# A change to a kernel

A Trainium2 kernel in raw Bass. Each change is traced through the code before it is run; then its result is given, and at the end why.

## The inputs

From the reference program:

~~~python
kernel_name = 'mk_seq_preln_d1_jaxref_r8_f338ad'
_drawn_inputs = setup_inputs
def setup_inputs(seed: int=0):
    np.random.seed(seed)
    _w = jnp.asarray
    def _L0_attn_setup():
        import jax, jax.numpy as jnp
        import numpy as np
        B, S, E, H, D = (4, 256, 128, 16, 64)
        def _large_negative_number(dtype):
            return jnp.asarray(-0.7 * jnp.finfo(dtype).max, dtype=dtype)
        key = jax.random.key(seed)
        k1, k2, k3 = jax.random.split(key, 3)
        x = jax.random.normal(k1, (B, S, E), dtype=jnp.float32)
        qkv_w = jax.random.normal(k2, (E, H, 3 * D), dtype=jnp.float32) * (1.0 / np.sqrt(E))
        qkv_b = jnp.zeros((H, 3 * D), dtype=jnp.float32)
        out_w = jax.random.normal(k3, (H, D, E), dtype=jnp.float32) * (1.0 / np.sqrt(H * D))
        out_b = jnp.zeros((E,), dtype=jnp.float32)
        return {'x': x, 'qkv_w': qkv_w, 'qkv_b': qkv_b, 'out_w': out_w, 'out_b': out_b}
    _L0_attn_in = _L0_attn_setup()
    def _L0_ffn_setup():
        import jax, jax.numpy as jnp
        import numpy as np
        TOP_K = 2
        def _ffn(x, gw, uw, dw):
            return jax.nn.silu(x @ gw.T) * (x @ uw.T) @ dw.T
        key = jax.random.key(seed)
        ks = jax.random.split(key, 8)
        w = lambda k, shape: jax.random.normal(k, shape, jnp.float32) * 0.02
        return dict(x=jax.random.normal(ks[0], (4, 256, 128), jnp.float32), gate_w=w(ks[1], (8, 128)), expert_gate=w(ks[2], (8, 352, 128)), expert_up=w(ks[3], (8, 352, 128)), expert_down=w(ks[4], (8, 128, 352)), shared_gate=w(ks[5], (352, 128)), shared_up=w(ks[6], (352, 128)), shared_down=w(ks[7], (128, 352)))
    _L0_ffn_in = _L0_ffn_setup()
    _d = {'L0_attn_x': _L0_attn_in['x'], 'L0_attn_qkv_w': _L0_attn_in['qkv_w'], 'L0_attn_qkv_b': _L0_attn_in['qkv_b'], 'L0_attn_out_w': _L0_attn_in['out_w'], 'L0_attn_out_b': _L0_attn_in['out_b'], 'L0_ffn_gate_w': _L0_ffn_in['gate_w'], 'L0_ffn_expert_gate': _L0_ffn_in['expert_gate'], 'L0_ffn_expert_up': _L0_ffn_in['expert_up'], 'L0_ffn_expert_down': _L0_ffn_in['expert_down'], 'L0_ffn_shared_gate': _L0_ffn_in['shared_gate'], 'L0_ffn_shared_up': _L0_ffn_in['shared_up'], 'L0_ffn_shared_down': _L0_ffn_in['shared_down']}
    _x0 = _d['L0_attn_x']
    _d['L0_attn_x'] = jax.random.normal(jax.random.fold_in(jax.random.key(seed), 1), (1, 2048, 128), dtype=_x0.dtype)
    del _x0
    return _d
def setup_inputs(seed=0):
    import zlib
    import numpy as np
    out = dict(_drawn_inputs(seed))
    spreads = {'L0_attn_qkv_b': (0.0, 0.1), 'L0_attn_out_b': (0.0, 0.1)}
    factors = {'L0_ffn_gate_w': 8.0,
     'L0_ffn_expert_gate': 8.0,
     'L0_ffn_expert_up': 8.0,
     'L0_ffn_expert_down': 8.0,
     'L0_ffn_shared_gate': 5.962,
     'L0_ffn_shared_up': 5.923,
     'L0_ffn_shared_down': 5.963}
    for name, (base, spread) in spreads.items():
        noise = np.random.default_rng([zlib.crc32(name.encode()), seed]).standard_normal(out[name].shape)
        drawn = base * np.exp(spread * noise) if base else spread * noise
        out[name] = jnp.asarray(drawn.astype(out[name].dtype))
    for name, factor in factors.items():
        out[name] = (out[name] * factor).astype(out[name].dtype)
    return out
~~~

## The kernel

This version passes the check below. Parts that the changes do not touch are left out, as marked.

~~~python
from contextlib import ExitStack
import concourse.bass as bass
from concourse import mybir
F32, F32R = mybir.dt.float32, mybir.dt.float32r
F16, BF16, U32 = mybir.dt.float16, mybir.dt.bfloat16, mybir.dt.uint32
ALU, ACT = mybir.AluOpType, mybir.ActivationFunctionType
AX_X = mybir.AxisListType.X
P = 128
T = 2048
BLK = 512
NB = T // BLK
NT = T // P
H, D = 16, 64
PAIRS = H // 2
VW = 2 * D + 1
GROUPS = [(b, p) for b in range(NB) for p in range(2 * (b + 1))]
NG = len(GROUPS)
PRING, STRING, BGRING = 4, 2, 2
LAG = 3
# ... lines 20 to 23 left out
EXPERTS = 8
SHARED = EXPERTS
# ... lines 26 to 29 left out
def spread(units, tasks):
    order, done = [], 0
    for k, unit in enumerate(units):
        order.append(unit)
        upto = -(-len(tasks) * (k + 1) // len(units))
        order += tasks[done:upto]
# ... lines 36 to 42 stand in the diff
        tasks = [("qk", b) for b in range(NB)] + [("v", q) for q in range(4)]
        tasks += [("max", t, c) for t in range(NT) for c in range((t + 4) // 4)]
        cost = {"qk": 1.2, "v": 0.8, "max": 0.6}
        share = [0.55 if GROUPS[n][1] == 2 * GROUPS[n][0] + 1 else 1.0 for n in range(MAX_SLOTS)]
        total = sum(cost[t[0]] for t in tasks)
        room, n = 0.0, -1
        for task in tasks:
            while room < cost[task[0]] / 2:
                n += 1
                room += total * share[n] / sum(share)
            slots[n].append(task)
# ... lines 54 to 61 stand in the diff
            slots[n + 1].append(("att_y", b))
    return slots
def count(slots):
    return sum(map(len, slots))
PROLOGUE = sum((s for s in background(1, False, False)), [])
PROLOGUE = [t for t in PROLOGUE if not t[0].startswith("att")]
# ... lines 68 to 70 left out
TAIL = [("att_t", 3), ("att_y", 3)]
BG_TOTAL = len(PROLOGUE) + N_FIRST + N_LOOP * (PAIRS - 2) + N_LAST + len(TAIL)
assert N_LOOP % BGRING == 0
def bg_base(i, first):
    return len(PROLOGUE) if first else (i - 1) * N_LOOP + (len(PROLOGUE) + N_FIRST)
def bg_bank(k_static):
    return k_static % BGRING
def wait(eng, sem, value):
    if not isinstance(value, int) or value > 0:
        eng.wait_ge(sem, value)
def layer_kernel(nc, x_t, qkv_w, qk_bias_in, v_bias, out_w, out_bias, gate_w_t, ffn_w, out_t):
    ctx = ExitStack()
    with ctx:
        def sb(name, shape, dtype):
            return ctx.enter_context(nc.sbuf_tensor(name, shape, dtype))
        def psum(name, shape, dtype):
            return ctx.enter_context(nc.psum_tensor(name, shape, dtype))
        def sem(name):
            return ctx.enter_context(nc.semaphore(name))
        res = sb("res", [P, T], F32)
        xn = sb("xn", [P, T], F32)
# ... lines 92 to 98 stand in the diff
        v32 = sb("v32", [P, 2, 4, D], F32)
        prob = sb("prob", [P, PRING, 2 * BLK], F32)
        p_hi = sb("p_hi", [P, PRING, 2 * BLK], F16)
        p_lo = sb("p_lo", [P, PRING, 2 * BLK], F16)
        row_max = sb("row_max", [P, NT, NB], F32)
# ... lines 104 to 111 stand in the diff
        w_raw = [sb(f"w_raw{s}", [P, 3 * D], F32) for s in range(2)]
        w_hi = [sb(f"w_hi{s}", [P, 2 * D], F32R) for s in range(2)]
        w_lo = [sb(f"w_lo{s}", [P, 2 * D], F32R) for s in range(2)]
        qk_bias = [sb(f"qk_bias{s}", [P, 1], F32) for s in range(2)]
# ... lines 116 to 127 left out
        gate_w = sb("gate_w", [P, EXPERTS], F32)
        lg = sb("lg", [P, NT, EXPERTS], F32)
        lg_max = sb("lg_max", [P, NT, 1], F32)
        pr = sb("pr", [P, NT, EXPERTS], F32)
# ... lines 132 to 135 left out
        top_w = sb("top_w", [P, NT, 2], F32)
        wsum = sb("wsum", [P, NT, 1], F32)
# ... lines 138 to 144 stand in the diff
        h_lo = sb("h_lo", [P, HRING, BLK], F32R)
        sq = prob[:, 0:2, :].rearrange("p a b -> p (a b)")
        std = prob[:, 2:4, :].rearrange("p a b -> p (a b)")
        pflat = prob[:, :, :].rearrange("p a b -> p (a b)")
# ... lines 149 to 156 stand in the diff
        pv = psum("pv", [P, 2, BLK], F32)
        pv4 = pv[:, :, 0:2 * VW].rearrange("p a (j c) -> p a j c", c=VW)
        mean_bank = [st[:, b // 2, b % 2, :] for b in range(NB)]
        y_bank = [bg[:, 0, :], bg[:, 1, :], pv[:, 0, :], pv[:, 1, :]]
        x_landed, small_landed = sem("x_landed"), sem("small_landed")
        head_w_landed = [sem(f"head_w_landed{s}") for s in range(2)]
        wo_landed, wo_hi_ready, wo_lo_ready = sem("wo_landed"), sem("wo_hi_ready"), sem("wo_lo_ready")
        w_hi_ready, w_lo_ready = sem("w_hi_ready"), sem("w_lo_ready")
        consts, pool_self = sem("consts"), sem("pool_self")
        ones_ready = sem("ones_ready")
        ln_mean, ln_centered, ln_sq, ln_var = sem("ln_mean"), sem("ln_centered"), sem("ln_sq"), sem("ln_var")
        ln_std, ln_rstd, xn_ready = sem("ln_std"), sem("ln_rstd"), sem("xn_ready")
        xn_hi_ready, xn_lo_ready = sem("xn_hi_ready"), sem("xn_lo_ready")
# ... lines 170 to 182 stand in the diff
        w_tok_landed, xw_ready, xw_hi_ready, xw_lo_ready = sem("w_tok_landed"), sem("xw_ready"), sem("xw_hi_ready"), sem("xw_lo_ready")
        e_hi_ready, e_lo_ready = sem("e_hi_ready"), sem("e_lo_ready")
# ... lines 185 to 191 stand in the diff
            if sub_on_pool(n):
                return lo_pool, G_head * pool_per_head + sum(sub_on_pool(k) for k in range(n + 1))
            return lo_dve, G_head * dve_per_head + sum(not sub_on_pool(k) for k in range(n + 1))
        def columns(n):
            b, p = GROUPS[n]
            return (256 if p == 2 * b + 1 else 0), BLK
        def ends_block(n):
            b, p = GROUPS[n]
            return p == 2 * b + 1
        def blk(b):
            return slice(b * BLK, (b + 1) * BLK)
        def tile(t):
            return slice(t * P, (t + 1) * P)
        def max_width(t, c):
            return min(BLK, P * (t + 1) - BLK * c)
        def v_quad(slot, q, lo, hi):
            return v_parts[slot][:, 4 * q:4 * q + 4, lo:hi]
        def pairs(eng, body):
            body(0, True, False)
            with eng.Fori(1, PAIRS - 1) as i:
                body(i, False, False)
            body(PAIRS - 1, False, True)
# ... lines 214 to 222 left out
        def _(sp):
            for b in range(NB):
                sp.dma_start(res[:, blk(b)], x_t[:, blk(b)]).then_inc(x_landed, 16)
            sp.dma_start(obias[:], out_bias).then_inc(small_landed, 16)
            sp.dma_start(gate_w[:], gate_w_t).then_inc(small_landed, 16)
            def head_weights(h, s):
                hs = bass.ds(h, 1)
                sp.dma_start(w_raw[s][:], qkv_w[:, hs, :].rearrange("e h d -> e (h d)")).then_inc(head_w_landed[s], 16)
                sp.dma_start(qk_bias[s][:], qk_bias_in[hs, :, :].rearrange("o p c -> (o p) c")).then_inc(head_w_landed[s], 16)
                sp.dma_start(vb[s][:], v_bias[hs, :].broadcast_to([P, D])).then_inc(head_w_landed[s], 16)
# ... lines 233 to 239 stand in the diff
            head_weights(0, 0)
            head_weights(1, 1)
            dup_and_shift(0, 0, len(PROLOGUE))
            def body(i, first, last):
                base = bg_base(i, first)
                for s in range(2):
                    h = i * 2 + s
                    tasks = sum(background(s, first, last), [])
                    sp.wait_ge(st_ready, h * NG + 1)
                    if s == 0:
                        wait(sp, wo_lo_ready, i)
                        sp.dma_start(wo_raw[:], out_w[bass.ds(i * P, P), :]).then_inc(wo_landed, 16)
# ... lines 252 to 256 left out
            pairs(sp, body)
            def expert_weights(p, s, expert):
                sp.dma_start(e_raw[s][:], ffn_w[bass.ds(expert, 1), :, :].rearrange("o p w -> (o p) w")
                             ).then_inc(e_landed[s], 16)
# ... lines 261 to 267 stand in the diff
                    return
                if not first:
                    sp.wait_ge(xw_ready, p * NB)
                sp.dma_start(w_tok[:], comb_dram[bass.ds(p, 1), :].broadcast_to([P, T])
# ... lines 272 to 274 left out
                sp.wait_ge(e_hi_ready, p + 1)
                sp.wait_ge(e_lo_ready, p + 1)
                expert_weights(p + 2, s, p + 1)
            passes(sp, body)
            for b in range(NB):
                done = (out_copied_act, out_copied_dve)[b % 2]
                sp.wait_ge(done, b // 2 + 1)
                sp.dma_start(out_t[:, blk(b)], xn[:, blk(b)]).then_inc(out_stored, 16)
            sp.wait_ge(out_stored, 16 * NB)
        @block.gpsimd
        def _(pool):
            nc.gpsimd.memset(ones_mean[:], 1.0 / P).then_inc(ones_ready, 1)
            nc.gpsimd.memset(eps[:], EPS).then_inc(consts, 1)
            nc.gpsimd.memset(p_bias[:], P_SCALE_LN).then_inc(consts, 1)
# ... lines 289 to 293 left out
            for i in (ident, ident_bf):
                nc.gpsimd.affine_select(out=i[:], in_=i[:], compare_op=ALU.not_equal, fill=1.0, base=0,
                                        pattern=[[-1, P]], channel_multiplier=1).then_inc(consts, 1)
            nc.gpsimd.affine_select(out=mask_rows[:], in_=mask_rows[:], compare_op=ALU.is_ge, fill=NEG, base=0,
                                    pattern=[[-1, P]], channel_multiplier=1).then_inc(consts, 1)
            nc.gpsimd.affine_select(out=mask_cols[:], in_=mask_cols[:], compare_op=ALU.is_ge, fill=NEG, base=0,
                                    pattern=[[1, P]], channel_multiplier=-1).then_inc(consts, 1)
            for s in range(2):
                nc.gpsimd.memset(v_parts[s][:, :, D:D + 1], 1.0).then_inc(consts, 1)
# ... lines 303 to 315 stand in the diff
                pool.wait_ge(exp_done, G + 1)
                ring = n % PRING
                a = prob[:, ring].rearrange("p (k c) -> p k c", k=2)[:, :, lo:hi]
# ... lines 319 to 335 stand in the diff
                for b in range(NB):
                    act.wait_ge(ln_centered, turn * NB + b + 1)
                    nc.scalar.activation(sq[:, blk(b)], xn[:, blk(b)], ACT.Square).then_inc(ln_sq, 1)
                for b in range(NB):
                    act.wait_ge(ln_var, turn * NB + b + 1)
                    nc.scalar.activation(std[:, blk(b)], y_bank[b], ACT.Sqrt, bias=eps[:]).then_inc(ln_std, 1)
                for b in range(NB):
                    act.wait_ge(xn_ready, turn * NB + b + 1)
                    nc.scalar.copy(xn_hi[:, blk(b)], xn[:, blk(b)]).then_inc(xn_hi_ready, 1)
            def split_head_weights(h, s, landed):
                act.wait_ge(head_w_landed[s], landed)
                nc.scalar.copy(w_hi[s][:], w_raw[s][:, 0:2 * D]).then_inc(w_hi_ready, 1)
# ... lines 348 to 365 stand in the diff
                act.wait_ge(st_ready, G + 1)
                wait(act, p_used, G - PRING + 1)
                src = st[:, n % STRING, :, lo:hi]
                o32 = prob[:, n % PRING].rearrange("p (k c) -> p k c", k=2)[:, :, lo:hi]
# ... lines 370 to 379 stand in the diff
            split_head_weights(1, 1, 48)
            for k, task in enumerate(PROLOGUE):
                background_task(task, k, bg_bank(k), 0, 0)
            def body(i, first, last):
                base, at = bg_base(i, first), bg_base(0 if first else 1, first)
                for s in range(2):
# ... lines 386 to 394 stand in the diff
                            base, at = base + 1, at + 1
                        if n == 10 and not last:
                            split_head_weights(h + 2, s, (i + 2) * 48)
                        if n == 10 and s == 0:
                            act.wait_ge(wo_landed, i * 16 + 16)
# ... lines 400 to 406 stand in the diff
            act.wait_ge(router, 1)
            nc.scalar.activation(pr[:], lg[:], ACT.Exp).then_inc(router_exp, 1)
            for b in range(NB):
                act.wait_ge(comb_t_ready, 1)
                nc.scalar.copy(comb_t[:, blk(b)], mean_bank[b][0:EXPERTS, :]).then_inc(comb_t_copied, 1)
            def expert_hi(p, s, landed):
                act.wait_ge(e_landed[s], landed)
                nc.scalar.copy(e_hi[s][:, 0:3 * FC * P], e_raw[s][:]).then_inc(e_hi_ready, 1)
            def hidden_hi(Q, q):
                act.wait_ge(h_ready, Q + 1)
                wait(act, down_done, Q - HRING + 1)
                nc.scalar.copy(h_hi[:, q % HRING], h32[q % HRING]).then_inc(h_hi_ready, 1)
            expert_hi(0, 1, 16)
            def body(p, s, first, last):
                for q in range(STEPS):
# ... lines 422 to 424 left out
                    if not (first and q == 0):
# ... lines 426 to 428 left out
                    if q == 2:
                        wait(act, down_done, p * STEPS)
                        expert_hi(p + 1, 1 - s, e_count(p, s))
                    if 3 <= q < 3 + NB:
                        b = q - 3
                        act.wait_ge(xw_ready, p * NB + b + 1)
                        nc.scalar.copy(xw_hi[1 - s][:, blk(b)], xw32[:, b % 2]).then_inc(xw_hi_ready, 1)
# ... lines 436 to 439 left out
            for b in (0, 2):
                act.wait_ge(down_done, 8 * STEPS + FC * (b + 1))
                nc.scalar.copy(xn[:, blk(b)], y_bank[b]).then_inc(out_copied_act, 1)
        @block.vector
        def _(dve):
            def layer_norm(turn):
                for b in range(NB):
                    dve.wait_ge(ln_mean, turn * NB + b + 1)
                    nc.vector.tensor_tensor(xn[:, blk(b)], res[:, blk(b)], mean_bank[b], ALU.subtract
                                            ).then_inc(ln_centered, 1)
                for b in range(NB):
                    dve.wait_ge(ln_std, turn * NB + b + 1)
                    nc.vector.reciprocal(std[:, blk(b)], std[:, blk(b)]).then_inc(ln_rstd, 1)
                    dve.wait_ge(ln_rstd, turn * NB + b + 1)
                    nc.vector.tensor_tensor(xn[:, blk(b)], xn[:, blk(b)], std[:, blk(b)], ALU.mult
                                            ).then_inc(xn_ready, 1)
                for b in range(NB):
                    dve.wait_ge(xn_hi_ready, turn * NB + b + 1)
                    nc.vector.tensor_tensor(xn_lo[:, blk(b)], xn[:, blk(b)], xn_hi[:, blk(b)], ALU.subtract
                                            ).then_inc(xn_lo_ready, 1)
            def split_head_weights(h, s):
                dve.wait_ge(w_hi_ready, h + 1)
                nc.vector.tensor_tensor(w_lo[s][:], w_raw[s][:, 0:2 * D], w_hi[s][:], ALU.subtract
                                        ).then_inc(w_lo_ready, 1)
            def background_task(task, k, bank, h, s, maxes, att):
# ... lines 465 to 477 stand in the diff
                    nc.vector.tensor_tensor(v32[:, q % 2], bg[:, bank].rearrange("p (r c) -> p r c", r=4)[:, :, D:P],
                                            vb[s][:].unsqueeze(1).broadcast_to([P, 4, D]), ALU.add
                                            ).then_inc(bg_drained, 1)
                elif task[0] == "max":
                    t, c = task[1:]
                    nc.vector.tensor_reduce(row_max[:, t, c:c + 1], bg[:, bank, 0:max_width(t, c)], AX_X,
                                            ALU.max).then_inc(bg_drained, 1)
                    if (t, c) == (NT - 1, NB - 1):
                        dve.wait_ge(bg_drained, k + 1)
                        nc.vector.tensor_reduce(neg_max[:], row_max[:], AX_X, ALU.max, negate=True
                                                ).then_inc(neg_max_ready, 1)
                elif task[0] == "shift":
# ... lines 490 to 498 stand in the diff
                                            ).then_inc(bg_drained, 1)
            def p_low(h, n):
                G = h * NG + n
# ... lines 502 to 504 left out
                a = prob[:, ring].rearrange("p (k c) -> p k c", k=2)[:, :, lo:hi]
# ... lines 506 to 522 stand in the diff
            layer_norm(0)
            dve.wait_ge(small_landed, 32)
            dve.wait_ge(consts, N_CONST)
            nc.vector.tensor_scalar(res[:], res[:], obias[:, 0:1], None, ALU.add).then_inc(res_ready, 1)
# ... lines 527 to 534 stand in the diff
                    h = i * 2 + s
                    slots = background(s, first, last)
                    for n in range(NG):
                        m = (n - LAG - 1) % NG
                        if ends_block(m) and not (first and s == 0 and m > n):
                            evacuate(h if m < n else h - 1, m, s if m < n else 1 - s)
                        m = (n - 1) % NG
                        units = [None]
                        if not sub_on_pool(m) and not (first and s == 0 and n == 0):
                            units.append((p_low, h if n else h - 1, m))
                        for item in spread(units, slots[n]):
                            if item is None:
                                continue
                            if callable(item[0]):
# ... lines 549 to 554 stand in the diff
                        if n == 10 and s == 0:
                            dve.wait_ge(wo_hi_ready, i + 1)
                            nc.vector.tensor_tensor(wo_lo[:], wo_raw[:], wo_hi[:], ALU.subtract
                                                    ).then_inc(wo_lo_ready, 1)
            pairs(dve, body)
            if not sub_on_pool(NG - 1):
                p_low(H - 1, NG - 1)
            evacuate(H - 1, NG - 1, 1)
            for k, task in zip((BG_TOTAL - 2, BG_TOTAL - 1), TAIL):
                background_task(task, k, bg_bank(k), None, None, None, PAIRS - 1)
# ... lines 565 to 571 left out
            logits = st[:, 0, 0, 0:NT * EXPERTS].rearrange("p (t e) -> p t e", e=EXPERTS)
            nc.vector.tensor_reduce(lg_max[:, :, 0], logits, AX_X, ALU.max).then_inc(router_max, 1)
            dve.wait_ge(router_max, 1)
            own(nc.vector.tensor_tensor(lg[:], logits, lg_max[:].broadcast_to([P, NT, EXPERTS]), ALU.subtract))
            dve.wait_ge(router_exp, 1)
            own(nc.vector.tensor_reduce(pr_sum[:, :, 0], pr[:], AX_X, ALU.add))
            own(nc.vector.reciprocal(pr_sum[:], pr_sum[:]))
            own(nc.vector.tensor_tensor(pr[:], pr[:], pr_sum[:].broadcast_to([P, NT, EXPERTS]), ALU.mult))
# ... lines 580 to 586 left out
            own(nc.vector.scalar_tensor_tensor(out=wsum[:, :, 0], in0=top[:, :, 0], scalar=1e-20, in1=top[:, :, 1],
                                               op0=ALU.add, op1=ALU.add))
            own(nc.vector.reciprocal(wsum[:], wsum[:]))
            own(nc.vector.tensor_tensor(top_w[:], top[:, :, 0:2], wsum[:].broadcast_to([P, NT, 2]), ALU.mult))
            for r in range(2):
                own(nc.vector.tensor_tensor(hot[:, r], iota8[:].broadcast_to([P, NT, EXPERTS]),
                                            top_atf[:, :, r:r + 1].broadcast_to([P, NT, EXPERTS]), ALU.is_equal))
                own(nc.vector.tensor_tensor(hot[:, r], hot[:, r],
                                            top_w[:, :, r:r + 1].broadcast_to([P, NT, EXPERTS]), ALU.mult))
            nc.vector.tensor_tensor(comb[:], hot[:, 0], hot[:, 1], ALU.add).then_inc(comb_ready, 1)
            def expert_lo(p, s):
                dve.wait_ge(e_hi_ready, p + 1)
                nc.vector.tensor_tensor(e_lo[s][:, 0:3 * FC * P], e_raw[s][:], e_hi[s][:, 0:3 * FC * P],
                                        ALU.subtract).then_inc(e_lo_ready, 1)
            def hidden_lo(Q, q):
                dve.wait_ge(h_hi_ready, Q + 1)
                nc.vector.tensor_tensor(h_lo[:, q % HRING], h32[q % HRING], h_hi[:, q % HRING],
                                        ALU.subtract).then_inc(h_lo_ready, 1)
            def weighted_input(p, b):
                if b == 0:
                    dve.wait_ge(w_tok_landed, p * 16 + 16)
                wait(dve, xw_lo_ready, p * NB + b - 1)
                nc.vector.tensor_tensor(xw32[:, b % 2], xn[:, blk(b)], w_tok[:, blk(b)], ALU.mult
                                        ).then_inc(xw_ready, 1)
            def weighted_lo(p, s, b):
                dve.wait_ge(xw_hi_ready, p * NB + b + 1)
                nc.vector.tensor_tensor(xw_lo[s][:, blk(b)], xw32[:, b % 2], xw_hi[s][:, blk(b)], ALU.subtract
                                        ).then_inc(xw_lo_ready, 1)
            expert_lo(0, 1)
            def body(p, s, first, last):
                for q in range(STEPS):
                    Q = p * STEPS + q
                    dve.wait_ge(silu_done, Q + 1)
                    nc.vector.tensor_tensor(h32[q % HRING], silu[q % HRING], st[:, q % 2, 1, :], ALU.mult
                                            ).then_inc(h_ready, 1)
                    if not (first and q == 0):
# ... lines 623 to 633 left out
            for b in (1, 3):
                dve.wait_ge(down_done, 8 * STEPS + FC * (b + 1))
                nc.vector.tensor_copy(xn[:, blk(b)], y_bank[b]).then_inc(out_copied_dve, 1)
        @block.tensor
        def _(pe):
# ... lines 639 to 642 left out
            def layer_norm(turn):
                for b in range(NB):
                    if turn == 0:
                        pe.wait_ge(x_landed, 16 * NB)
                    nc.tensor.matmul(mean_bank[b], ones_mean[:], res[:, blk(b)], start=True, stop=True
                                     ).then_inc(ln_mean, 1)
                for b in range(NB):
                    pe.wait_ge(ln_sq, turn * NB + b + 1)
                    nc.tensor.matmul(y_bank[b], ones_mean[:], sq[:, blk(b)], start=True, stop=True
                                     ).then_inc(ln_var, 1)
            def background_task(task, k, bank, h, s, pair):
                wait(pe, bg_drained, k - BGRING + 1)
                if task[0] == "qk":
                    b = task[1]
                    if b == 0:
                        pe.wait_ge(w_lo_ready, h + 1)
                    mm3(bg[:, bank], w_hi[s][:], w_lo[s][:], xn_hi[:, blk(b)], xn_lo[:, blk(b)], True, True
                        ).then_inc(bg_ready, 1)
                elif task[0] == "v":
                    for r in range(4):
                        mm = nc.tensor.matmul(bg[:, bank, tile(r)], xn[:, tile(4 * task[1] + r)],
                                              w_raw[s][:, D:3 * D], start=True, stop=True)
                    mm.then_inc(bg_ready, 1)
                elif task[0] == "max":
# ... lines 667 to 677 stand in the diff
                    mm.then_inc(bg_ready, 1)
                elif task[0] == "shift":
                    pe.wait_ge(neg_max_ready, h + 1)
# ... lines 681 to 693 stand in the diff
                b, p = GROUPS[n]
                lo, hi = columns(n)
                if k == 0:
                    wait(pe, exp_done, G - STRING + 1)
                if k == 0 and n == 0:
                    pe.wait_ge(shift_landed, h * 16 + 16)
                kt = 2 * p + k
# ... lines 701 to 707 stand in the diff
                    j = kt - 4 * b
                    mm = nc.tensor.matmul(st[:, n % STRING, k, tile(j)], ident_bf[:], mask_cols[:],
# ... lines 710 to 712 left out
            def p_times_v(h, s, n, k):
                b, p = GROUPS[n]
                if k == 0:
                    if n == 0:
                        pe.wait_ge(v_lo_ready, h * 4 + 4)
                    if p == 0:
                        wait(pe, pv_drained, h * NB + b)
                    pe.wait_ge(*lo_sem(h, n))
                kt = 2 * p + k
                for j in range(max(0, kt - 4 * b), 4):
                    out = pv4[:, j // 2, j % 2, :]
                    cols = slice(k * BLK + j * P, k * BLK + (j + 1) * P)
                    nc.tensor.matmul(out, p_hi[:, n % PRING, cols], v_parts[s][:, kt, :],
                                     start=(kt == 0 and j % 2 == 0), stop=False, skip_group_check=True)
                    mm = nc.tensor.matmul(out[:, 0:D + 1], p_lo[:, n % PRING, cols], v_parts[s][:, kt, 0:D + 1],
                                          start=False, stop=(kt == 4 * b + j), skip_group_check=True)
                if k == 1:
                    mm.then_inc(p_used, 1)
# ... lines 731 to 733 left out
            pe.wait_ge(consts, N_CONST)
            for k, task in enumerate(PROLOGUE):
                background_task(task, k, bg_bank(k), 0, 0, None)
            def body(i, first, last):
                base, at = bg_base(i, first), bg_base(0 if first else 1, first)
                for s in range(2):
                    h = i * 2 + s
                    slots = background(s, first, last)
                    for n in range(NG):
                        m = (n - LAG) % NG
# ... lines 744 to 746 left out
                        elif not (first and s == 0):
                            units += [(p_times_v, h - 1, 1 - s, m, 0), (p_times_v, h - 1, 1 - s, m, 1)]
                        for item in spread(units, slots[n]):
                            if callable(item[0]):
                                item[0](*item[1:])
                                continue
                            background_task(item, base, bg_bank(at), h + 1, 1 - s, i if s else i - 1)
                            base, at = base + 1, at + 1
            pairs(pe, body)
            for n in range(NG - LAG, NG):
                for k in range(2):
                    p_times_v(H - 1, 1, n, k)
            for k, task in zip((BG_TOTAL - 2, BG_TOTAL - 1), TAIL):
                background_task(task, k, bg_bank(k), None, None, PAIRS - 1)
            pe.wait_ge(bg_drained, BG_TOTAL)
            layer_norm(1)
            pe.wait_ge(xn_ready, 2 * NB)
            for t in range(NT):
                mm = nc.tensor.matmul(st[:, 0, 0, t * EXPERTS:(t + 1) * EXPERTS], xn[:, tile(t)], gate_w[:],
# ... lines 766 to 768 left out
            for t in range(NT):
                mm = nc.tensor.transpose(mean_bank[t // 4][0:EXPERTS, tile(t % 4)], comb[:, t, :], ident[:])
            mm.then_inc(comb_t_ready, 1)
            pe.wait_ge(ln_std, 2 * NB)
            for b in range(NB):
                nc.tensor.matmul(y_bank[b], ident[:], res[:, blk(b)], start=True, stop=False, skip_group_check=True)
# ... lines 775 to 782 left out
            def body(p, s, first, last):
                pe.wait_ge(e_lo_ready, p + 1)
                for q in range(STEPS):
                    Q = p * STEPS + q
                    b, c = divmod(q, FC)
                    wait(pe, h_ready, Q - 1)
                    g = slice(c * P, (c + 1) * P)
                    u = slice((FC + c) * P, (FC + c + 1) * P)
                    if not first and c == 0:
                        pe.wait_ge(xw_lo_ready, (p - 1) * NB + b + 1)
                    up_hi, up_lo = (xn_hi, xn_lo) if first else (xw_hi[s], xw_lo[s])
                    mm3(st[:, q % 2, 0, :], e_hi[s][:, g], e_lo[s][:, g], xn_hi[:, blk(b)], xn_lo[:, blk(b)],
                        True, True)
                    mm3(st[:, q % 2, 1, :], e_hi[s][:, u], e_lo[s][:, u], up_hi[:, blk(b)], up_lo[:, blk(b)],
# ... lines 797 to 805 left out
def kernel(L0_attn_x, L0_attn_qkv_w, L0_attn_qkv_b, L0_attn_out_w, L0_attn_out_b, L0_ffn_gate_w,
# ... lines 807 to 823 left out
    bias = np.asarray(L0_attn_qkv_b)
# ... lines 825 to 836 left out
    args = [nc.dram_tensor(n, a.shape, mybir.dt.from_np(a.dtype), kind="ExternalInput").ap()
            for n, a in arrays.items()]
    args.append(nc.dram_tensor("out_t", (P, T), F32, kind="ExternalOutput").ap())
# ... lines 840 to 842 left out
~~~

## The check

Each version is built for the chip and then run in the instruction-level simulator with its race detector on. The run must end, and the outputs must be finite and agree with the reference within bounds. A version can fail by a data race, a semaphore race, a deadlock, NaN or inf, wrong values, a read of memory that it has not written, or a refusal by the build. The simulator fills memory that was never written with NaN and refuses most reads of bytes that still belong to an earlier tile.

## Change 1, to the kernel above

~~~diff
--- before.py
+++ after.py
@@ -36,7 +36,7 @@
         done = upto
     return order
 def sub_on_pool(n):
-    return n % 5 != 2
+    return n % 5 not in (1, 3)
 def background(s, first, last):
     slots = [[] for _ in range(NG)]
     if not (last and s == 1):
@@ -54,8 +54,8 @@
             room -= cost[task[0]]
         slots[SHIFT_SLOT].append(("shift",))
     if s == 0 and not first:
-        slots[3].append(("att_t", 3))
-        slots[4].append(("att_y", 3))
+        slots[4].append(("att_t", 3))
+        slots[5].append(("att_y", 3))
     if s == 1:
         for b, n in ((0, 6), (1, 10), (2, 16)):
             slots[n].append(("att_t", b))
@@ -92,7 +92,7 @@
         xn_hi = sb("xn_hi", [P, T], F32R)
         xn_lo = sb("xn_lo", [P, T], F32R)
         q_hihi = [sb(f"q_hihi{s}", [P, T], F32R) for s in range(2)]
-        k_hilo = [sb(f"k_hilo{s}", [P, T], F32R) for s in range(2)]
+        k_lohi = [sb(f"k_lohi{s}", [P, T], F32R) for s in range(2)]
         q_lo_shift = [sb(f"q_lo_shift{s}", [P, T], F32R) for s in range(2)]
         k_hi_one = [sb(f"k_hi_one{s}", [P, T], F32R) for s in range(2)]
         v_parts = [sb(f"v_parts{s}", [P, NT, VW], F16) for s in range(2)]
@@ -104,8 +104,10 @@
         neg_max = sb("neg_max", [P, NT], F32)
         shift_row = sb("shift_row", [NT, P], F32R)
         attn = sb("attn", [P, NT, 2 * D], F32)
-        pv_low = sb("pv_low", [P, 4, D], F32)
+        qk32 = sb("qk32", [P, 2, BLK], F32)
+        pv32 = sb("pv32", [P, 4, VW], F32)
         pv_sum = sb("pv_sum", [P, 4, D], F32)
+        att32 = sb("att32", [P, BLK], F32)
         rden = sb("rden", [P, 4, 1], F32)
         att_hi = sb("att_hi", [P, BLK], F32R)
         att_lo = sb("att_lo", [P, BLK], F32R)
@@ -138,7 +140,6 @@
         iota8 = sb("iota8", [P, 1, EXPERTS], F32)
         hot = sb("hot", [P, 2, NT, EXPERTS], F32)
         comb = sb("comb", [P, NT, EXPERTS], F32)
-        comb_t = sb("comb_t", [EXPERTS, T], F32)
         xw32 = sb("xw32", [P, 2, BLK], F32)
         e_raw = [sb(f"e_raw{s}", [P, 3 * FC * P], F32) for s in range(2)]
         h_hi = sb("h_hi", [P, HRING, BLK], F32R)
@@ -149,8 +150,9 @@
         silu = [pflat[:, k * BLK:(k + 1) * BLK] for k in range(HRING)]
         h32 = [pflat[:, (HRING + k) * BLK:(HRING + k + 1) * BLK] for k in range(HRING)]
         e_hi, e_lo = k_hi_one, q_lo_shift
-        xw_hi, xw_lo = q_hihi, k_hilo
+        xw_hi, xw_lo = q_hihi, k_lohi
         w_tok = attn[:, :, :].rearrange("p a b -> p (a b)")
+        comb_t = w_tok[0:EXPERTS, :]
         comb_dram = nc.dram_tensor("comb_dram", [EXPERTS, T], F32, kind="Internal").ap()
         st = psum("st", [P, STRING, 2, BLK], F32)
         bg = psum("bg", [P, BGRING, BLK], F32)
@@ -170,13 +172,14 @@
         res_ready = sem("res_ready")
         st_ready, exp_done = sem("st_ready"), sem("exp_done")
         lo_dve, lo_pool = sem("lo_dve"), sem("lo_pool")
-        p_used, pv_low_ready, pv_drained = sem("p_used"), sem("pv_low_ready"), sem("pv_drained")
+        p_used, rden_ready, pv_drained, attn_ready = sem("p_used"), sem("rden_ready"), sem("pv_drained"), sem("attn_ready")
         evac_self = sem("evac_self")
         bg_ready, bg_drained = sem("bg_ready"), sem("bg_drained")
         qk_hi_ready, qk_dup_landed = sem("qk_hi_ready"), sem("qk_dup_landed")
+        q_lo_ready, k_lo_ready = sem("q_lo_ready"), sem("k_lo_ready")
         v_hi_ready, v_lo_ready = sem("v_hi_ready"), sem("v_lo_ready")
         neg_max_ready, shift_landed = sem("neg_max_ready"), sem("shift_landed")
-        att_hi_ready = sem("att_hi_ready")
+        att_hi_ready, att_lo_ready = sem("att_hi_ready"), sem("att_lo_ready")
         logits_ready, router_max, router, router_exp, comb_ready = sem("logits_ready"), sem("router_max"), sem("router"), sem("router_exp"), sem("comb_ready")
         comb_t_ready, comb_t_copied, comb_stored = sem("comb_t_ready"), sem("comb_t_copied"), sem("comb_stored")
         e_landed = [sem(f"e_landed{s}") for s in range(2)]
@@ -185,7 +188,7 @@
         gu_ready, silu_done, h_ready = sem("gu_ready"), sem("silu_done"), sem("h_ready")
         h_hi_ready, h_lo_ready, down_done = sem("h_hi_ready"), sem("h_lo_ready"), sem("down_done")
         out_copied_act, out_copied_dve, out_stored = sem("out_copied_act"), sem("out_copied_dve"), sem("out_stored")
-        N_CONST = 13
+        N_CONST = 12
         pool_per_head = sum(sub_on_pool(n) for n in range(NG))
         dve_per_head = NG - pool_per_head
         def lo_sem(G_head, n):
@@ -233,7 +236,7 @@
             def dup_and_shift(h, s, shift_count):
                 sp.wait_ge(qk_hi_ready, h * NB + NB)
                 sp.dma_start(q_hihi[s][D:P, :].bitcast(F32), q_hihi[s][0:D, :].bitcast(F32)).then_inc(qk_dup_landed, 16)
-                sp.dma_start(k_hi_one[s][0:D, :].bitcast(F32), k_hilo[s][0:D, :].bitcast(F32)).then_inc(qk_dup_landed, 16)
+                sp.dma_start(k_hi_one[s][0:D, :].bitcast(F32), k_lohi[s][D:P, :].bitcast(F32)).then_inc(qk_dup_landed, 16)
                 sp.wait_ge(bg_drained, shift_count)
                 sp.dma_start(q_lo_shift[s][D:D + 1, :].bitcast(F32),
                              shift_row[:, :].bitcast(F32)).then_inc(shift_landed, 16)
@@ -261,7 +264,7 @@
             expert_weights(0, 1, SHARED)
             expert_weights(1, 0, 0)
             sp.wait_ge(comb_t_copied, 4)
-            sp.dma_start(comb_dram, comb_t[:]).then_inc(comb_stored, 16)
+            sp.dma_start(comb_dram, comb_t).then_inc(comb_stored, 16)
             sp.wait_ge(comb_stored, 16)
             def body(p, s, first, last):
                 if last:
@@ -303,13 +306,23 @@
             nc.gpsimd.memset(row_max[:], -3.0e38).then_inc(consts, 1)
             nc.gpsimd.iota(iota8[:, 0, :], pattern=[[1, EXPERTS]], base=0, channel_multiplier=0,
                            allow_small_or_imprecise_dtypes=True).then_inc(consts, 1)
-            nc.gpsimd.memset(pv_sum[:], 0.0).then_inc(consts, 1)
             def v_low(h, s, q):
                 pool.wait_ge(v_hi_ready, h * 4 + q + 1)
                 nc.gpsimd.tensor_tensor(v_quad(s, q, D + 1, VW), v32[:, q % 2], v_quad(s, q, 0, D),
                                         ALU.subtract).then_inc(v_lo_ready, 1)
-            for q in range(4):
-                v_low(0, 0, q)
+            def background_task(task, k, h, s, pair):
+                if task[0] == "qk":
+                    b = task[1]
+                    pool.wait_ge(qk_hi_ready, h * NB + b + 1)
+                    nc.gpsimd.tensor_tensor(q_lo_shift[s][0:D, blk(b)], qk32[0:D, b % 2], q_hihi[s][0:D, blk(b)],
+                                            ALU.subtract).then_inc(q_lo_ready, 1)
+                elif task[0] == "v":
+                    v_low(h, s, task[1])
+                elif task[0] == "att_t":
+                    pool.wait_ge(att_hi_ready, pair * NB + task[1] + 1)
+                    nc.gpsimd.tensor_tensor(att_lo[:], att32[:], att_hi[:], ALU.subtract).then_inc(att_lo_ready, 1)
+            for task in PROLOGUE:
+                background_task(task, None, 0, 0, None)
             def p_low(h, n):
                 G = h * NG + n
                 lo, hi = columns(n)
@@ -319,17 +332,30 @@
                 b = p_hi[:, ring].rearrange("p (k c) -> p k c", k=2)[:, :, lo:hi]
                 o = p_lo[:, ring].rearrange("p (k c) -> p k c", k=2)[:, :, lo:hi]
                 nc.gpsimd.tensor_tensor(o, a, b, ALU.subtract).then_inc(lo_pool, 1)
+            def normalise(h, s, n):
+                b = GROUPS[n][0]
+                B = h * NB + b
+                pool.wait_ge(rden_ready, B + 1)
+                nc.gpsimd.tensor_tensor(pv_sum[:], pv32[:, :, 0:D], pv32[:, :, D + 1:VW], ALU.add
+                                        ).then_inc(evac_self, 1)
+                pool.wait_ge(evac_self, B + 1)
+                nc.gpsimd.tensor_tensor(attn[:, 4 * b:4 * b + 4, s * D:(s + 1) * D], pv_sum[:],
+                                        rden[:].broadcast_to([P, 4, D]), ALU.mult).then_inc(attn_ready, 1)
             def body(i, first, last):
                 for s in range(2):
                     h = i * 2 + s
                     slots = background(s, first, last)
                     for n in range(NG):
                         for task in slots[n]:
-                            if task[0] == "v":
-                                v_low(h + 1, 1 - s, task[1])
+                            background_task(task, None, h + 1, 1 - s, i if s else i - 1)
+                        m = (n - LAG - 1) % NG
+                        if ends_block(m) and not (first and s == 0 and m > n):
+                            normalise(h if m < n else h - 1, s if m < n else 1 - s, m)
                         if sub_on_pool(n):
                             p_low(h, n)
             pairs(pool, body)
+            normalise(H - 1, 1, NG - 1)
+            background_task(TAIL[0], None, None, None, PAIRS - 1)
         @block.scalar
         def _(act):
             def layer_norm(turn):
@@ -348,18 +374,16 @@
             def background_task(task, k, bank, h, s):
                 if task[0] == "qk":
                     b = task[1]
-                    act.wait_ge(bg_ready, k + 1)
-                    nc.scalar.activation(q_hihi[s][0:D, blk(b)], bg[0:D, bank], ACT.Identity,
-                                         bias=qk_bias[s][0:D, :])
-                    nc.scalar.activation(k_hilo[s][0:D, blk(b)], bg[D:P, bank], ACT.Identity,
-                                         bias=qk_bias[s][D:P, :]).then_inc(qk_hi_ready, 1)
+                    act.wait_ge(bg_drained, k + 1)
+                    nc.scalar.copy(q_hihi[s][0:D, blk(b)], qk32[0:D, b % 2])
+                    nc.scalar.copy(k_lohi[s][D:P, blk(b)], qk32[D:P, b % 2]).then_inc(qk_hi_ready, 1)
                 elif task[0] == "v":
                     q = task[1]
                     act.wait_ge(bg_drained, k + 1)
                     nc.scalar.copy(v_quad(s, q, 0, D), v32[:, q % 2]).then_inc(v_hi_ready, 1)
                 elif task[0] == "att_t":
-                    act.wait_ge(bg_ready, k + 1)
-                    nc.scalar.copy(att_hi[:], bg[:, bank]).then_inc(att_hi_ready, 1)
+                    act.wait_ge(bg_drained, k + 1)
+                    nc.scalar.copy(att_hi[:], att32[:]).then_inc(att_hi_ready, 1)
             def exps(h, n):
                 G = h * NG + n
                 lo, hi = columns(n)
@@ -370,10 +394,6 @@
                 o16 = p_hi[:, n % PRING].rearrange("p (k c) -> p k c", k=2)[:, :, lo:hi]
                 nc.scalar.activation(o32, src, ACT.Exp, bias=p_bias[:], scale=D ** -0.5)
                 nc.scalar.activation(o16, src, ACT.Exp, bias=p_bias[:], scale=D ** -0.5).then_inc(exp_done, 1)
-            def evacuate(h, n):
-                act.wait_ge(p_used, h * NG + n + 1)
-                nc.scalar.copy(pv_low[:].rearrange("p (a j) d -> p a j d", a=2),
-                               pv4[:, :, :, D + 1:VW]).then_inc(pv_low_ready, 1)
             act.wait_ge(consts, N_CONST)
             layer_norm(0)
             split_head_weights(0, 0, 48)
@@ -386,9 +406,6 @@
                     h = i * 2 + s
                     slots = background(s, first, last)
                     for n in range(NG):
-                        m = (n - LAG - 1) % NG
-                        if ends_block(m) and not (first and s == 0 and m > n):
-                            evacuate(h if m < n else h - 1, m)
                         exps(h, n)
                         for task in slots[n]:
                             background_task(task, base, bg_bank(at), h + 1, 1 - s)
@@ -400,7 +417,6 @@
                             wait(act, bg_drained, base)
                             nc.scalar.copy(wo_hi[:], wo_raw[:]).then_inc(wo_hi_ready, 1)
             pairs(act, body)
-            evacuate(H - 1, NG - 1)
             k = BG_TOTAL - 2
             background_task(TAIL[0], k, bg_bank(k), None, None)
             layer_norm(1)
@@ -465,13 +481,10 @@
                 dve.wait_ge(bg_ready, k + 1)
                 if task[0] == "qk":
                     b = task[1]
-                    dve.wait_ge(qk_hi_ready, h * NB + b + 1)
-                    nc.vector.scalar_tensor_tensor(out=q_lo_shift[s][0:D, blk(b)], in0=bg[0:D, bank],
-                                                   scalar=qk_bias[s][0:D, :], in1=q_hihi[s][0:D, blk(b)],
-                                                   op0=ALU.add, op1=ALU.subtract)
-                    nc.vector.scalar_tensor_tensor(out=k_hilo[s][D:P, blk(b)], in0=bg[D:P, bank],
-                                                   scalar=qk_bias[s][D:P, :], in1=k_hilo[s][0:D, blk(b)],
-                                                   op0=ALU.add, op1=ALU.subtract).then_inc(bg_drained, 1)
+                    wait(dve, q_lo_ready, h * NB + b - 1)
+                    wait(dve, k_lo_ready, h * NB + b - 1)
+                    nc.vector.tensor_scalar(qk32[:, b % 2], bg[:, bank], qk_bias[s][:, 0:1], None, ALU.add
+                                            ).then_inc(bg_drained, 1)
                 elif task[0] == "v":
                     q = task[1]
                     wait(dve, v_lo_ready, h * 4 + q - 1)
@@ -490,9 +503,8 @@
                     wait(dve, shift_landed, h * 16)
                     nc.vector.tensor_copy(shift_row[:], bg[0:NT, bank, 0:P]).then_inc(bg_drained, 1)
                 elif task[0] == "att_t":
-                    dve.wait_ge(att_hi_ready, att * NB + task[1] + 1)
-                    nc.vector.tensor_tensor(att_lo[:], bg[:, bank], att_hi[:], ALU.subtract
-                                            ).then_inc(bg_drained, 1)
+                    wait(dve, att_lo_ready, att * NB + task[1])
+                    nc.vector.tensor_copy(att32[:], bg[:, bank]).then_inc(bg_drained, 1)
                 elif task[0] == "att_y":
                     b = task[1]
                     nc.vector.tensor_tensor(res[:, blk(b)], res[:, blk(b)], bg[:, bank], ALU.add
@@ -506,17 +518,23 @@
                 b = p_hi[:, ring].rearrange("p (k c) -> p k c", k=2)[:, :, lo:hi]
                 o = p_lo[:, ring].rearrange("p (k c) -> p k c", k=2)[:, :, lo:hi]
                 nc.vector.tensor_tensor(o, a, b, ALU.subtract).then_inc(lo_dve, 1)
+            def key_low(h, s, b):
+                dve.wait_ge(qk_hi_ready, h * NB + b + 1)
+                nc.vector.tensor_tensor(k_lohi[s][0:D, blk(b)], qk32[D:P, b % 2], k_lohi[s][D:P, blk(b)],
+                                        ALU.subtract).then_inc(k_lo_ready, 1)
+            def after(h, s, task, queue):
+                if queue:
+                    key_low(h, s, queue.pop())
+                if task[0] == "qk":
+                    queue.append(task[1])
             def evacuate(h, n, s):
                 b = GROUPS[n][0]
                 B = h * NB + b
-                dve.wait_ge(pv_low_ready, B + 1)
-                nc.vector.reciprocal(rden[:].rearrange("p (a j) o -> p a j o", a=2), pv4[:, :, :, D:D + 1])
-                nc.vector.tensor_tensor(pv_sum[:].rearrange("p (a j) d -> p a j d", a=2), pv4[:, :, :, 0:D],
-                                        pv_low[:].rearrange("p (a j) d -> p a j d", a=2), ALU.add
-                                        ).then_inc(evac_self, 1)
-                dve.wait_ge(evac_self, B + 1)
-                nc.vector.tensor_tensor(attn[:, 4 * b:4 * b + 4, s * D:(s + 1) * D], pv_sum[:],
-                                        rden[:].broadcast_to([P, 4, D]), ALU.mult).then_inc(pv_drained, 1)
+                wait(dve, attn_ready, B)
+                dve.wait_ge(p_used, h * NG + n + 1)
+                nc.vector.tensor_copy(pv32[:].rearrange("p (a j) c -> p a j c", a=2), pv4).then_inc(pv_drained, 1)
+                dve.wait_ge(pv_drained, B + 1)
+                nc.vector.reciprocal(rden[:], pv32[:, :, D:D + 1]).then_inc(rden_ready, 1)
             for s in range(2):
                 nc.vector.memset(k_hi_one[s][D:D + 1, :].bitcast(F32), 1.0).then_inc(consts, 1)
             dve.wait_ge(x_landed, 16 * NB)
@@ -527,8 +545,10 @@
             dve.wait_ge(res_ready, 1)
             split_head_weights(0, 0)
             split_head_weights(1, 1)
+            queue = []
             for k, task in enumerate(PROLOGUE):
                 background_task(task, k, bg_bank(k), 0, 0, None, None)
+                after(0, 0, task, queue)
             def body(i, first, last):
                 base, at = bg_base(i, first), bg_base(0 if first else 1, first)
                 for s in range(2):
@@ -549,6 +569,7 @@
                                 item[0](*item[1:])
                                 continue
                             background_task(item, base, bg_bank(at), h + 1, 1 - s, None, i if s else i - 1)
+                            after(h + 1, 1 - s, item, queue)
                             base, at = base + 1, at + 1
                         if n == 10 and not last:
                             split_head_weights(h + 2, s)
@@ -667,11 +688,13 @@
                     t, c = task[1:]
                     if (t, c) == (0, 0):
                         pe.wait_ge(qk_dup_landed, h * 32 + 32)
+                        pe.wait_ge(q_lo_ready, h * NB + NB)
+                        pe.wait_ge(k_lo_ready, h * NB + NB)
                     width = max_width(t, c)
                     wide = max(256, width)
                     diagonal = c == t // 4
                     mm = nc.tensor.matmul(bg[:, bank, 0:wide], q_hihi[s][:, tile(t)],
-                                          k_hilo[s][:, c * BLK:c * BLK + wide], start=True, stop=not diagonal)
+                                          k_lohi[s][:, c * BLK:c * BLK + wide], start=True, stop=not diagonal)
                     if diagonal:
                         mm = nc.tensor.matmul(bg[:, bank, width - P:width], ident_bf[:], mask_rows[:],
                                               start=False, stop=True)
@@ -681,13 +704,13 @@
                     nc.tensor.transpose(bg[0:NT, bank, 0:P], neg_max[:], ident[:]).then_inc(bg_ready, 1)
                 elif task[0] == "att_t":
                     b = task[1]
-                    pe.wait_ge(pv_drained, (pair * 2 + 1) * NB + b + 1)
+                    pe.wait_ge(attn_ready, (pair * 2 + 1) * NB + b + 1)
                     for r in range(4):
                         mm = nc.tensor.transpose(bg[:, bank, tile(r)], attn[:, 4 * b + r, :], ident[:])
                     mm.then_inc(bg_ready, 1)
                 elif task[0] == "att_y":
                     pe.wait_ge(wo_lo_ready, pair + 1)
-                    pe.wait_ge(bg_drained, k)
+                    pe.wait_ge(att_lo_ready, pair * NB + task[1] + 1)
                     mm3(bg[:, bank], wo_hi[:], wo_lo[:], att_hi[:], att_lo[:], True, True).then_inc(bg_ready, 1)
             def scores(h, s, n, k):
                 G = h * NG + n
@@ -701,7 +724,7 @@
                 out = st[:, n % STRING, k, lo:hi]
                 q = slice(b * BLK + lo, b * BLK + hi)
                 diagonal = kt >= 4 * b
-                nc.tensor.matmul(out, k_hilo[s][:, tile(kt)], q_hihi[s][:, q], start=True, stop=False)
+                nc.tensor.matmul(out, k_lohi[s][:, tile(kt)], q_hihi[s][:, q], start=True, stop=False)
                 mm = nc.tensor.matmul(out, k_hi_one[s][0:D + 1, tile(kt)], q_lo_shift[s][0:D + 1, q],
                                       start=False, stop=not diagonal)
                 if diagonal:
~~~

### Trace

1. Hunks in order.
 - `sub_on_pool`: 12 of 20 groups on Pool, 8 on DVE (was 16 and 4).
 - `att_t`/`att_y` 3 move to slots 4 and 5.
 - `k_hilo` becomes `k_lohi`.
 - Buffers: `pv_low` goes; `qk32`, `pv32`, `att32` come. `comb_t` becomes a view of `attn`.
 - Semaphores: `pv_low_ready` goes; `rden_ready`, `attn_ready`, `q_lo_ready`, `k_lo_ready`, `att_lo_ready` come. `N_CONST` 12.
 - SP: `k_hi_one` is filled from `k_lohi[D:P]`.
 - Pool: gets the q low part, `att_lo` and `normalise`.
 - ACT: reads SBUF copies instead of `bg`, and loses `evacuate`.
 - DVE: drains `bg` to SBUF, gets `key_low` behind a one-task queue, and copies `pv`.
 - PE: waits follow the new semaphores.

2. Constants. Increments of `consts` in print: eps, p_bias (2), two identities (4), two masks (6), two `v_parts` (8), row_max and iota (10), two `k_hi_one` rows from DVE (12). The removed `pv_sum` memset was the thirteenth. `pv_sum` is wholly written by Pool's first add before its read. 12 agrees.

3. Space. Per partition: 4096 + 2064 + 2048 = 8208 bytes added, 1024 + 8192 = 9216 removed. It shrinks.

4. Split subtraction. Pool takes n%5 in {0,2,4}; DVE takes 1 and 3. `lo_sem` counts through the same function, and both engines issue in rising n. Group 19 is 4 mod 5, so Pool takes it and the DVE trailing `p_low` stays off. Counts are 12 and 8 per head, consistent across heads.

5. Key layout. Products: partitions 0:64 give k_lo·q_hi, 64:128 give k_hi·q_hi through the duplicated `q_hihi[s][D:P, :]`. The second matmul uses `k_hi_one[0:D]`, copied from `k_lohi[D:P]`, against q_lo. The three terms are those of the old order. ACT writes k_hi at D:P; `key_low` writes `k_lohi[s][0:D]` from `qk32[D:P]` minus `k_lohi[D:P]`. Both SBUF inputs start at partition 64, so the Trainium skill's different-quadrant hazard does not arise. Values hold.

6. `qk32` ring of two. DVE before block b waits for `q_lo_ready` and `k_lo_ready` at h*4+b-1. For h=0, b=2 that is 1: block 0 consumed by Pool and by DVE. Is `key_low(0)` issued by then? After qk0 the queue is [0]; after qk1 it is popped and `key_low(0)` issued, then 1 appended. qk2 waits for 1: met. qk3 waits for 2: `key_low(1)` was issued after qk2. v0 pops block 3. For h=1, b=0 the wait is 3 (head 0, block 2), b=1 is 4. ACT's reads lie before `qk_hi_ready`, on which both consumers wait. The queue is empty at each head's end, since v tasks follow qk, so the traced loop carries nothing.

7. Consumers of the low halves. PE at max (0,0) waits for `q_lo_ready` and `k_lo_ready` at h*4+4, and `qk_dup_landed`. Four v tasks stand between qk3 and max (0,0), so DVE reaches `key_low(3)` at v0 without needing max. Scores come after these on PE. Overwrite two heads later: PE's qk is issued after the old scores, and the Trainium skill states that matmuls complete in program order; `bg_ready`, then `bg_drained`, `qk_hi_ready`, carry that to DVE, ACT and Pool. The DMA reads of `q_hihi` and `k_lohi` precede `qk_dup_landed`, which PE waited for.

8. Bias. ACT no longer reads `qk_bias`; DVE does, after `bg_ready`. PE's qk waited for `w_lo_ready`, which follows `w_hi_ready` and ACT's wait of 48 (three DMAs). The bytes have landed. The refill's call is in lines left out, but the only remaining read now ends before `bg_drained`, as DVE's former read did.

9. `bg` banks. Only DVE reads them now; PE's `bg_drained` wait of k-1 frees bank k%2. ACT waits for `bg_drained` k+1 and reads SBUF. No bank conflict between ACT and PE can arise here.

10. Does `key_low` close a cycle? It needs ACT's qk copy of slot n, which follows `exps(n)`, which needs both scores of n. PE may hold one task between score halves. Task k there needs tasks through k-2 drained; DVE's drain of k-2 needs at most the `key_low` of task k-4. That task belongs to an earlier slot, whose exponentials do not need slot n's scores. No cycle.

11. Evacuation. Block ends are groups 1, 5, 11, 19; DVE evacuates at slots 5, 9, 15 and 3 of the next head. It waits for `attn_ready` B, then `p_used`; copies all 129 columns; increments `pv_drained`; waits for itself; writes `rden`. The p_hi matmul writes all `VW` columns, so none is unwritten. Pool waits for `rden_ready` B+1, adds `pv32[:, :, 0:D]` and `pv32[:, :, D+1:VW]` (64 columns each), waits for `evac_self`, multiplies. Next block B+1 on DVE waits for `attn_ready` B+1, so `pv32`, `rden` and, through `rden_ready`, `pv_sum` are protected. Pool reads only SBUF, as it must.

12. Does normalisation stall the ring? PE at slot 5 (group 2) waits for `pv_drained` of block 0; DVE gives it in slot 5 after Pool's slot 3 normalisation of block 3 of the previous head. That needs DVE slot 3 and `p_used` of group 19, issued by PE in slot 2. Pool slot 3 tasks need ACT, DVE and PE work of slot 3 only. PE group n-3 needs Pool slot n-3 or DVE slot n-2. All edges point back.

13. Attention transpose. Block 3: normalise in Pool slot 3, PE transpose slot 4, DVE copy to `att32`, ACT `att_hi`, Pool `att_lo` in slot 4, PE `att_y` slot 5. The moved slots put Pool's wait after its own normalise; at slot 3 Pool would have met the `att_hi_ready` wait first. Blocks 0, 1, 2 normalise at 5, 9, 15 and transpose at 6, 10, 16. `att_y` waits for `att_lo_ready` pair*4+b+1, which also covers `att_hi`. The next `att32` write waits for pair*4+b, and `att_hi`/`att_lo` rewrites follow a PE transpose issued after the old `att_y`. `wo_hi` is replaced at n=10, after slot 5, behind `bg_drained` base.

14. `attn` reuse. Next pair's Pool write of block b follows `p_used` from a matmul issued after the old transpose. Tail: DVE evacuates, Pool runs `normalise(H - 1, 1, NG - 1)` and then `TAIL[0]`; argument order matches. ACT's tail copy releases Pool. No wait is missing.

15. `comb_t` over `attn`. ACT writes it after `comb_t_ready`, a PE transpose later than all attention transposes. SP stores after 4 copies, waits for `comb_stored` 16, and only then loads `w_tok`. Both uses are ordered.

16. Operand rules. Pool's subtractions write F32R from F32 and F32R, which DVE did before; the Trainium skill does not say that Pool may not. That is the remaining doubt on the build side.

17. Weighing. No fault was found. The riskiest new access is the `qk32` overwrite against `key_low` and Pool; it is closed by `wait(dve, k_lo_ready, h * NB + b - 1)` and its `q_lo_ready` twin. A pass is forecast, with the F32R output on Pool as leftover doubt.

Verdict before the run: it passes the check (chance of passing: 85 in 100).

### Result

The version passed the check.

## Why change 1 passed

A near version failed with a data race:

~~~text
RaceCondition: Single-core race (core 0)
WRITE(qk32) without proper synchronization with prior op READ(qk32) which is DVE instruction #24, but this WRITE is only synchronized with DVE instructions through #22.
Prior Instruction I-2119 : DVE TensorTensor wait:S[qk_hi_ready]>=1 out=[dt.float32r@k_lohi0_set:[[2048, 64], [1, 512]]] in=[dt.float32@qk32_set+65536:[[1024, 64], [1, 512]], dt.float32r@k_lohi0_set+131072:[[2048, 64], [1, 512]]] op=AluOpType.subtract  update:S[k_lo_ready]++1
[cut]
~~~

From that version to this one:

~~~diff
--- before.py
+++ after.py
@@ -55,6 +55,6 @@
         slots[SHIFT_SLOT].append(("shift",))
     if s == 0 and not first:
-        slots[3].append(("att_t", 3))
-        slots[4].append(("att_y", 3))
+        slots[4].append(("att_t", 3))
+        slots[5].append(("att_y", 3))
     if s == 1:
         for b, n in ((0, 6), (1, 10), (2, 16)):
@@ -483,4 +483,5 @@
                     b = task[1]
                     wait(dve, q_lo_ready, h * NB + b - 1)
+                    wait(dve, k_lo_ready, h * NB + b - 1)
                     nc.vector.tensor_scalar(qk32[:, b % 2], bg[:, bank], qk_bias[s][:, 0:1], None, ALU.add
                                             ).then_inc(bg_drained, 1)
~~~

The tightest place is the two-slot ring `qk32[:, b % 2]`. Each slot has three readers: ACT's copies, Pool's subtraction for q, and DVE's own `key_low` for k. DVE then overwrites the slot two blocks later with `nc.vector.tensor_scalar(qk32[:, b % 2], ...)`.

ACT's reads are covered through `qk_hi_ready`, on which Pool and `key_low` wait. Pool's read is covered by `wait(dve, q_lo_ready, h * NB + b - 1)`. The reader on DVE itself needs `wait(dve, k_lo_ready, h * NB + b - 1)`: for h=0, b=2 it asks for 1, which is `key_low` of block 0.

The near version lacks that line. Its message names a WRITE of `qk32` against DVE instruction #24, the TensorTensor with `wait:S[qk_hi_ready]>=1` and `S[k_lo_ready]++1`, which is `key_low(0)`; the write is synchronized only through #22. So the rule, from the message, is that DVE issue order alone does not order the write behind an earlier read on the same engine; a completion wait does. The Bass rules likewise say same-engine waits are often required. The passing version has the wait, and `queue` issues `key_low(0)` after qk1, before the wait at qk2, so it does not block.

On a chip. No chip run of this version is shown, and a pass in the simulator leaves that open.

The trace in hindsight. Step 6 decided it: it ran the ring by hand, found `key_low(0)` issued before the wait of 1 at b=2, and step 17 named the `k_lo_ready` wait as the closing line, which the near run confirms.

Step 13's "`att_hi`/`att_lo` rewrites follow a PE transpose issued after the old `att_y`" holds: the slots are 4, 5 in the head s=0 of each body but the first and 6, 7, 10, 11, 16, 17 in the head s=1 of each body, so every transpose comes after the previous `att_y`. Step 9's "Only DVE reads them now" is too wide. It is true of the background tasks, but ACT still reads the `bg` banks as `y_bank[0]` and `y_bank[1]` in `layer_norm`, and `y_bank[0]` in its output copies. The change does not touch those reads, and the forecast did not rest on them.

Step 8 leaned on left-out lines for the `qk_bias` refill. The pass settles, for the build and simulator, step 16's doubt over Pool writing F32R. The earlier `att_t` slot was not run alone.

To carry over. When a change adds a staging ring that an engine both writes and reads, check that its overwrite waits on the completion of its own earlier read as well as on the other engines' reads, and that this read is issued before the wait.
